# A change to a kernel

A Trainium2 kernel in raw Bass. Each change is traced through the code before it is run; then its result is given, and at the end why.

## The inputs

The reference program's inputs, by name, type and shape:

~~~text
x: float32 [32, 112, 256]
ctx_1024: float32 [32, 375, 256]
mask_BxS2_bk1: bool [32, 375]
L0_attn_q_a: float32 [16, 256, 64]
L0_attn_q_b: float32 [16, 64, 16]
L0_attn_k_a: float32 [16, 256, 64]
L0_attn_k_b: float32 [16, 64, 16]
L0_attn_v_w: float32 [256, 256]
L0_attn_v_b: float32 [256]
L0_attn_o_w: float32 [256, 256]
L0_attn_o_b: float32 [256]
L0_xattn_Wq: float32 [256, 512]
L0_xattn_Wkv: float32 [256, 1024]
L0_xattn_Wo: float32 [512, 256]
L0_xattn_ln_x_g: float32 [256]
L0_xattn_ln_x_b: float32 [256]
L0_xattn_ln_l_g: float32 [256]
L0_xattn_ln_l_b: float32 [256]
L0_xattn_ln_o_g: float32 [256]
L0_xattn_ln_o_b: float32 [256]
L0_ffn_router_w: float32 [256, 8]
L0_ffn_router_b: float32 [8]
L0_ffn_W1: float32 [8, 256, 128]
L0_ffn_b1: float32 [8, 128]
L0_ffn_W2: float32 [8, 128, 256]
L0_ffn_b2: float32 [8, 256]
L1_attn_W_DQ: float32 [256, 64]
L1_attn_W_UQ: float32 [64, 256]
L1_attn_W_QR: float32 [64, 128]
L1_attn_W_DKV: float32 [256, 64]
L1_attn_W_UK: float32 [64, 256]
L1_attn_W_UV: float32 [64, 256]
L1_attn_W_KR: float32 [256, 8]
L1_attn_W_O: float32 [256, 256]
L1_xattn_Wq: float32 [256, 256]
L1_xattn_Wk: float32 [256, 256]
L1_xattn_Wv: float32 [256, 256]
L1_xattn_Wo: float32 [256, 256]
L1_xattn_bo: float32 [256]
L1_ffn_wq: float32 [256, 256]
L1_ffn_wk: float32 [256, 256]
L1_ffn_wv: float32 [256, 256]
L1_ffn_wp: float32 [256, 256]
L1_ffn_wo: float32 [256, 256]
L1_ffn_ln1_g: float32 [256]
L1_ffn_ln1_b: float32 [256]
L1_ffn_ln2_g: float32 [256]
L1_ffn_ln2_b: float32 [256]
L1_ffn_sel_w: float32 [256, 32]
L1_ffn_keys: float32 [32, 256, 128]
L1_ffn_values: float32 [32, 128, 256]
~~~

## The kernel

This version passes the check below. Parts that the changes do not touch are left out, as marked.

~~~python
from contextlib import ExitStack
import numpy as np
import concourse.bass as bass
from concourse import mybir
F32 = mybir.dt.float32
U8 = mybir.dt.uint8
ACT = mybir.ActivationFunctionType
ALU = mybir.AluOpType
AX_X = mybir.AxisListType.X
P = 128
T = 112
D = 256
DC = D // P
H = 16
HD = D // H
SLOT = 32
HS = P // SLOT
HG = H // HS
S2 = 375
CC = 3
CK = S2 // CC
KQ = S2 + T
XH, XD = 8, 64
# ... lines 24 to 29 left out
BIG = 1.5e38
# ... lines 31 to 39 left out
TOKENS = 32 * T
TILES = TOKENS * K1 // P + E1 - 1
PADDED = TILES + 1
REGION = TOKENS
# ... lines 44 to 49 left out
def constants():
    c = np.zeros((P, TABLE_W), np.float32)
    def put(name, a):
# ... lines 53 to 60 left out
    put("keep0", np.tile(np.where(causal, BIG, -BIG), (1, HS)))
    put("keep1T", np.tile(np.where(causal.T, 80.0, -1e30), (1, HS)))
# ... lines 63 to 65 left out
    put("cosX", np.tile(np.cos(ang).T, (P // 8, 1)))
    put("sinX", np.concatenate([np.tile(-np.sin(ang).T, (8, 1)), np.tile(np.sin(ang).T, (8, 1))]))
# ... lines 68 to 89 left out
    put("slot0", np.tile(np.arange(E1) * REGION + 1, (P, 1)))
    put("reply", np.arange(T)[:, None] * K1 + (np.arange(4)[:, None] * T * K1 + np.arange(K1)[None, :]).reshape(1, -1))
    put("step", np.tile(np.arange(TOKENS // P) * P, (P, 1)))
    put("tile", np.tile(np.arange(PADDED), (P, 1)))
# ... lines 94 to 101 left out
    def __init__(self, eng, sem, once=None):
        self.eng, self.sem, self.once = eng, sem, once
# ... lines 104 to 143 left out
def at_least(eng, sem, n):
    if not isinstance(n, int) or n > 0:
        eng.wait_ge(sem, n)
# ... lines 147 to 168 left out
def decoder(nc, t):
    NB = t["x"].shape[0]
    whole = ExitStack()
    with whole:
# ... lines 173 to 183 left out
            def sem(name):
                sems.append(nc.alloc_semaphore(f"{tag}_{name}"))
                return sems[-1]
            return sb, psum, sem
        sb, _, _ = allocators(whole, "g")
        X = sb("residual", [P, NB, D])
        C = sb("constants", [P, CONST_W])
        half = sb("minus_half", [P, 4])
# ... lines 192 to 195 left out
        with ExitStack() as layer1:
# ... lines 197 to 200 left out
            W1, ahead = layer1_weights(nc, G, layer1)
# ... lines 202 to 216 left out
def load_layer0(nc, G, stack, background):
    t, NB = G["t"], G["NB"]
    sb, _, sem = G["alloc"](stack, "w0")
# ... lines 220 to 232 left out
    with ExitStack() as own:
        sbt, psum, sem = G["alloc"](own, "p0")
# ... lines 235 to 269 left out
        def _(pool):
            for n in ("q", "k"):
                pool.memset(low[n][1][:], 0.0).then_inc(low_zeroed, 1)
            pool.memset(G["half"][:], -0.5).then_inc(zeroed, 1)
# ... lines 274 to 312 left out
def frames(eng, NB, body, chain=None, ahead=AHEAD, behind=BEHIND, turns=2, unroll=None):
# ... lines 314 to 331 left out
def attention(nc, G, stack, cfg):
    NB, const = G["NB"], G["const"]
    plan = cfg.plan
    U = plan.units
    sb, psum, sem = G["alloc"](stack, cfg.tag)
    scores = [psum("scores0"), psum("scores1")]
# ... lines 338 to 344 left out
    top, minus_top = sb("top", [P, 2, nh]), sb("minus_top", [P, 2, nh])
# ... lines 346 to 353 left out
    scored, scores_free, maxed, tops_ready = sem("scored"), sem("scores_free"), sem("maxed"), sem("tops_ready")
    exped, turned, copied, valued = sem("exped"), sem("turned"), sem("copied"), sem("valued")
    inverse_ready = sem("inverse_ready")
    dve_chain, dve_once, pool_chain = sem("dve_chain"), sem("dve_once"), sem("pool_chain")
    wide_ready = sem("wide_ready")
    cfg.normed_ready = sem("normed_ready")
    cfg.scores_free, cfg.valued, cfg.wide_ready = scores_free, valued, wide_ready
# ... lines 361 to 388 left out
    def _(pe):
        cfg.pe_start(pe)
        def body(e, par):
            for s in range(U):
                if unit(e, s, 0):
                    b, u, n = unit(e, s, 0)
                    at_least(pe, scores_free if cfg.bounds else exped, n - 1)
                    cfg.pe_scores(pe, b, u, par, scores[u % 2]).then_inc(scored, 1)
                if unit(e, s, 2):
                    b, u, n = unit(e, s, 2)
                    pe.wait_ge(exped, n + 1)
# ... lines 400 to 403 left out
                    ins.then_inc(turned, 1)
# ... lines 405 to 417 left out
    def _(act):
        cfg.act_start(act)
        def body(e, par):
            for s in range(U):
                if unit(e, s, 2):
                    b, u, n = unit(e, s, 2)
                    act.wait_ge(turned, n + 1)
# ... lines 425 to 427 left out
                if unit(e, s, cfg.exp_lag):
# ... lines 429 to 440 left out
                    ins.then_inc(exped, 1)
                if s == 2 and not missing(e - 3):
                    act.wait_ge(inverse_ready, e - 3 + 1)
                    cfg.reuse(act, "spread", e - 3)
                    nc.scalar.activation(inverse_wide[0:T, :].rearrange("t (h r) -> t h r", h=U * nh),
                                         bc(inverse[0:T, :], 2, 4 * P // (U * nh)), ACT.Copy).then_inc(wide_ready, 1)
# ... lines 447 to 450 left out
    def _(dve):
        chain = Chain(dve, dve_chain, once=dve_once)
        cfg.dve_start(dve, chain)
        def body(e, par):
            for s in range(U):
                if unit(e, s, 0):
# ... lines 457 to 459 left out
                    dve.wait_ge(scored, n + 1)
# ... lines 461 to 464 left out
                    nc.vector.tensor_reduce(top[0:T, u % 2, :], hold if cfg.bounds else bank, AX_X,
                                            ALU.max).then_inc(maxed, 1)
                    dve.wait_ge(maxed, n + 1)
# ... lines 468 to 471 left out
                if s == 1 and not missing(e - 3):
                    b = e - 3
                    dve.wait_ge(exped, (b + 1) * U)
# ... lines 475 to 477 left out
class Flow:
    def __init__(self, banks, steps, bankless=("stats", "scale", "scores", "bound", "exp"), ahead=AHEAD, behind=BEHIND, turns=2, unroll=None):
        self.banks, self.names, self.bankless = banks, [name for name, _ in steps], bankless
        self.ahead, self.behind, self.turns, self.unroll = ahead, behind, turns, unroll
        self.age = dict(steps)
        self.order = [name for name in self.names if name not in bankless]
        self.n = len(self.order)
    def spot_of(self, name, b):
        return self.order.index(name), b + self.age[name]
class Timetable(Flow):
    def __init__(self, banks, steps, bankless, NB, turns, behind, grouped, until):
        super().__init__(banks, steps, bankless, ahead=NB, behind=behind, turns=turns)
        self.grouped, self.until, self.NB = grouped, until, NB
# ... lines 491 to 503 left out
    NB, plan = G["NB"], cfg.plan
    sb, psum, sem = G["alloc"](stack, cfg.tag)
    cfg.scores = psum("scores", (P, HS * 512))
# ... lines 507 to 514 left out
    last = max((NB - 1 + plan.age[name], c) for c, name in enumerate(plan.order))
# ... lines 516 to 550 left out
        self.stats, self.mv = sb(f"stats{tag}", [P, 6]), sb(f"mv{tag}", [P, 2])
        self.var, self.rstd = sb(f"var{tag}", [P, 1]), sb(f"rstd{tag}", [P, 1])
        self.var_ready, self.rstd_ready = sem(f"var_ready{tag}"), sem(f"rstd_ready{tag}")
class Phase:
    pairs = False
    bounds = True
    scale = 1.0
# ... lines 558 to 562 left out
        self.NB = G["NB"]
# ... lines 564 to 573 left out
    def allocate_norm(self, sb, sem, tag=""):
# ... lines 575 to 582 left out
        self.nc.gpsimd.tensor_tensor(n.rstd[0:T, :], n.var[0:T, :], self.G["half"][0:T, 0:1],
                                     ALU.pow).then_inc(n.rstd_ready, 1)
# ... lines 585 to 587 left out
    def end_pe(self, pe, name, b, par, c, e, wo):
        nc, ring = self.nc, self.ring
        bank = ring.claim(pe, c, e)
        if name == "spread":
            pe.wait_ge(self.wide_ready, b + 1)
# ... lines 593 to 627 left out
        last = {}
# ... lines 629 to 675 left out
class LatentAttention(Phase):
    tag = "x0"
    scale = XD ** -0.5 * XD ** -0.5
    def __init__(self, nc, G, W):
        super().__init__(nc, G, W)
        self.plan = Flow(4, [("s0", 2), ("s1", 2), ("heads0", 3), ("k0", 1), ("k1", 1), ("s2", 2), ("heads1", 3), ("q0", 1),
# ... lines 682 to 685 left out
                         bankless=("stats", "again", "scale", "finish", "s0", "s1", "s2", "s3", "n0", "n1", "n2", "n3"))
    def allocate(self, sb, sem):
# ... lines 688 to 701 left out
        self.top, self.minus_top = sb("top", [P, 2, 2]), sb("minus_top", [P, 2, 2])
# ... lines 703 to 710 left out
        self.scored, self.scores_free, self.tops_ready = sem("scored"), sem("scores_free"), sem("tops_ready")
        self.exped, self.inverse_ready, self.weighted = sem("exped"), sem("inverse_ready"), sem("weighted")
# ... lines 713 to 718 left out
    def pool_start(self, pool, chain):
        pool.memset(self.minus_one[:, :], -1.0).then_inc(self.power_ready, 1)
        pool.wait_ge(self.power_ready, 1)
        pool.memset(self.keep[:, S2:XK - 1], BIG).then_inc(self.set_up, 1)
        pool.memset(self.keep[:, XK - 1:XK], -BIG).then_inc(self.set_up, 1)
        pool.memset(self.kv[:, :, XK - 1:XK], 0.0).then_inc(self.set_up, 1)
    def pool(self, pool, name, b, par, chain):
# ... lines 726 to 728 left out
            self.nc.gpsimd.tensor_tensor(self.crstd[0:CK, :], self.cvar[0:CK, :], self.G["half"][0:CK, 0:CC],
                                         ALU.pow).then_inc(self.crstd_ready, 1)
# ... lines 731 to 734 left out
        elif name in ("n0", "n1", "n2", "n3"):
            m = int(name[1])
            pool.wait_ge(self.exped, b * XH + 2 * m + 2)
# ... lines 738 to 744 left out
    def pe(self, pe, name, b, par, c, body):
# ... lines 746 to 756 left out
        elif name in ("q0", "q1"):
# ... lines 758 to 765 left out
        elif name in ("k0", "k1", "k2", "k3"):
# ... lines 767 to 776 left out
        elif name in ("v0", "v1", "v2", "v3"):
# ... lines 778 to 783 left out
        elif name in ("s0", "s1", "s2", "s3"):
# ... lines 785 to 789 left out
            for i in range(2):
                half = slice(XD * i, XD * (i + 1))
# ... lines 792 to 794 left out
            ins.then_inc(self.scored, 1)
# ... lines 796 to 803 left out
        elif name in ("heads0", "heads1"):
            bank = ring.claim(pe, c, body)
            half = int(name[5])
# ... lines 807 to 827 left out
    def act(self, act, name, b, par, c, body):
# ... lines 829 to 840 left out
        elif name in ("q0", "q1"):
            half = slice(2 * int(name[1]), 2 * int(name[1]) + 2)
# ... lines 843 to 849 left out
        elif name in ("k0", "k1", "k2", "k3"):
            self.copy_out(act, c, body, self.k[par][:, int(name[1]), :], lambda bank: bank[:, 0:XK])
        elif name in ("v0", "v1", "v2", "v3"):
# ... lines 853 to 855 left out
        elif name in ("s0", "s1", "s2", "s3"):
            m = int(name[1])
            act.wait_ge(self.tops_ready, b * 4 + m + 1)
            for i in range(2):
                u = 2 * m + i
                nc.scalar.activation(self.probs[u % 6][0:T, :], self.held[m % 2][0:T, i, :], ACT.Exp, scale=self.scale,
                                     bias=self.minus_top[0:T, m % 2, i:i + 1],
                                     accum_out=self.sums[par][0:T, u:u + 1]).then_inc(self.exped, 1)
# ... lines 864 to 878 left out
    def dve(self, dve, name, b, par, c, body, chain):
# ... lines 880 to 892 left out
        elif name in ("s0", "s1", "s2", "s3"):
# ... lines 894 to 900 left out
            dve.wait_ge(self.scored, n + 1)
# ... lines 902 to 923 left out
        elif name in ("heads0", "heads1"):
            half = int(name[5])
# ... lines 926 to 935 left out
        elif name == "finish":
            project, at = self.plan.spot_of("project", b)
# ... lines 938 to 948 left out
    def load(b, par, before=None):
# ... lines 950 to 968 left out
class Streamed(Phase):
# ... lines 970 to 974 left out
    def pe_heads(self, pe, b, par, c, body):
        bank = self.ring.claim(pe, c, body)
        pe.wait_ge(self.exped, b + 1)
# ... lines 978 to 982 left out
    def pe_probs(self, pe, name, b, c, body):
        j = int(name[1])
        bank = self.ring.claim(pe, c, body)
        pe.wait_ge(self.exped, b + 1)
# ... lines 987 to 1044 left out
class CausalAttention(Streamed):
    tag = "a0"
    scale = HD ** -0.5
    def __init__(self, nc, G, W):
        super().__init__(nc, G, W)
        self.plan = Flow(4, [("stats", 0), ("scores", 2), ("f0", 3), ("k", 1), ("bound", 2), ("f1", 3), ("f2", 3), ("scale", 0),
                             ("top", 2), ("f3", 3), ("bias", 0), ("less", 2), ("onT", 4), ("q", 1), ("heads", 3), ("xT", 0),
                             ("v", 1), ("exp", 2), ("back", 3), ("project", 4)],
                         bankless=("stats", "scale", "bias", "scores", "bound", "top", "less", "exp"))
    def allocate(self, sb, sem):
# ... lines 1055 to 1057 left out
        self.xT = [sb(f"xT{i}", [P, DC, T]) for i in range(2)]
# ... lines 1059 to 1065 left out
        self.scored, self.bounded, self.topped = sem("scored"), sem("bounded"), sem("topped")
        self.lessened, self.exped = sem("lessened"), sem("exped")
# ... lines 1068 to 1082 left out
    def pe(self, pe, name, b, par, c, body):
# ... lines 1084 to 1086 left out
        elif name in ("q", "k"):
# ... lines 1088 to 1090 left out
        elif name == "scores":
# ... lines 1092 to 1100 left out
            ins.then_inc(self.scored, 1)
        elif name in ("f0", "f1", "f2", "f3"):
# ... lines 1103 to 1111 left out
    def act(self, act, name, b, par, c, body):
# ... lines 1113 to 1128 left out
        elif name == "exp":
            act.wait_ge(self.lessened, b + 1)
            self.reuse(act, "f3", b)
            nc.scalar.activation(self.probs[0:T, :, :], self.held[0:T, :, :], ACT.Exp, scale=self.scale).then_inc(self.exped, 1)
        elif name in ("f0", "f1", "f2", "f3"):
# ... lines 1134 to 1143 left out
    def dve(self, dve, name, b, par, c, body, chain):
# ... lines 1145 to 1155 left out
        elif name == "bound":
            dve.wait_ge(self.scored, b + 1)
            at_least(dve, self.exped, b)
            nc.vector.scalar_tensor_tensor(
                self.held[0:T, :, :].rearrange("t (j i) k -> t j (i k)", j=HS),
                self.scores[0:T, :].rearrange("t (j c) -> t j c", c=512)[:, :, 0:4 * T], -BIG,
                bc(self.const("keep0", T), 1, HS), ALU.max, ALU.min).then_inc(self.bounded, 1)
        elif name == "top":
            dve.wait_ge(self.bounded, b + 1)
            nc.vector.tensor_reduce(self.tops[0:T, :], self.held[0:T, :, :], AX_X, ALU.max).then_inc(self.topped, 1)
# ... lines 1166 to 1174 left out
class RotaryAttention(Streamed):
    tag = "a1"
    scale = 24 ** -0.5
    def __init__(self, nc, G, W):
        super().__init__(nc, G, W)
        self.plan = Flow(4, [("stats", 0), ("scores", 2), ("q", 1), ("turnk", 1), ("onT", 4), ("scale", 0), ("heads", 3),
                             ("bound", 2), ("kc", 1), ("xT", 0), ("turnq", 1), ("v", 1), ("c", 0), ("kr", 0), ("exp", 2),
                             ("project", 4), ("back", 3)])
    def allocate(self, sb, sem):
        self.norm = self.allocate_norm(sb, sem)
        self.allocate_end(sb, sem)
        self.xn, self.xT = sb("xn", [P, D]), sb("xT", [P, DC, T])
        self.c, self.kr, self.q_raw = sb("c", [P, T]), sb("kr", [P, T]), sb("q_raw", [P, HG, T])
        self.q_plain, self.q_turned = sb("q_plain", [P, HG, T]), sb("q_turned", [P, HG, T])
        self.kr_plain, self.kr_turned = sb("kr_plain", [P, T]), sb("kr_turned", [P, T])
        self.q = [sb(f"q{i}", [P, HG, T]) for i in range(2)]
        self.k = [sb(f"k{i}", [P, HG, T]) for i in range(2)]
        self.v = [sb(f"v{i}", [P, H, SLOT]) for i in range(2)]
        self.clipped = sb("clipped", [P, HS, HG * T])
        self.probsT = [sb(f"probsT{i}", [P, HS, HG * T]) for i in range(2)]
        self.xn_ready, self.q_ready = sem("xn_ready"), sem("q_ready")
        self.set_up, self.scored, self.clipped_ready, self.exped = sem("set_up"), sem("scored"), sem("clipped_ready"), sem("exped")
# ... lines 1197 to 1200 left out
    def pool(self, pool, name, b, par, chain):
        if name == "stats":
            self.norm_power(pool, self.norm, b)
    def pe(self, pe, name, b, par, c, body):
        nc, ring, W = self.nc, self.ring, self.W
        if name == "scores":
# ... lines 1207 to 1209 left out
            for g in range(HG):
                for a in range(HS):
                    slot = slice(SLOT * a, SLOT * (a + 1))
                    ins = nc.tensor.matmul(self.scores[0:T, 512 * a + g * T:512 * a + (g + 1) * T],
                                           self.k[par][slot, g, :], self.q[par][slot, g, :], start=True, stop=True)
            ins.then_inc(self.scored, 1)
        elif name == "xT":
            self.pe_transpose(pe, name, b, c, body, self.xn, self.xn_ready, b + 1)
        elif name in ("c", "kr"):
# ... lines 1219 to 1225 left out
        elif name in ("q", "kc"):
# ... lines 1227 to 1229 left out
            for g in range(HG):
# ... lines 1231 to 1233 left out
        elif name in ("turnq", "turnk"):
# ... lines 1235 to 1245 left out
        elif name == "onT":
# ... lines 1247 to 1253 left out
        elif name == "project":
            self.pe_project(pe, b, c, body, W["ao"])
    def act(self, act, name, b, par, c, body):
        if name == "xT":
            self.copy_out(act, c, body, self.xT[:].rearrange("p f t -> p (f t)"), lambda bank: bank[:, 0:DC * T])
        elif name in ("c", "kr"):
# ... lines 1260 to 1262 left out
        elif name == "q":
            self.copy_out(act, c, body, self.q_raw[:].rearrange("p g t -> p (g t)"), lambda bank: bank[:, 0:HG * T])
        elif name == "v":
            if isinstance(b, int) and b == 0:
# ... lines 1267 to 1269 left out
        elif name == "exp":
            act.wait_ge(self.clipped_ready, b + 1)
            self.nc.scalar.activation(self.probsT[par][0:T, :, :], self.clipped[0:T, :, :], ACT.Exp,
                                      scale=self.scale).then_inc(self.exped, 1)
        elif name == "heads":
            self.act_heads(act, b, c, body)
        elif name == "onT":
            self.act_onT(act, b, c, body)
    def dve(self, dve, name, b, par, c, body, chain):
        nc, ring, X, const = self.nc, self.ring, self.X, self.const
        if name == "stats":
            self.norm_stats(self.norm, X[0:T, b, :], chain)
        elif name == "scale":
            self.reuse(dve, "xT", b)
            self.norm_scale(dve, self.norm, b, self.xn[0:T, :], X[0:T, b, :]).then_inc(self.xn_ready, 1)
            if isinstance(b, int) and b == 0:
                for i in range(2):
                    nc.vector.memset(self.v[i][:], 1.0).then_inc(self.set_up, 1)
        elif name == "bound":
            dve.wait_ge(self.scored, b + 1)
            at_least(dve, self.exped, b)
            nc.vector.scalar_tensor_tensor(self.clipped[0:T, :, :],
                                           self.scores[0:T, :].rearrange("t (a c) -> t a c", c=512)[:, :, 0:HG * T], -80.0,
                                           bc(const("keep1T", T), 1, HS), ALU.max, ALU.min).then_inc(self.clipped_ready, 1)
        elif name == "turnq":
            bank = ring.take(dve, c, body)
            chain.link(nc.vector.tensor_tensor(self.q_plain[:], self.q_raw[:], bc(const("cosA"), 1, HG), ALU.mult))
            ring.freed(nc.vector.tensor_tensor(self.q_turned[:], bank[:, 0:HG * T].rearrange("p (g t) -> p g t", g=HG),
                                               bc(const("sinA"), 1, HG), ALU.mult), c)
# ... lines 1299 to 1307 left out
        elif name == "kc":
            bank = ring.take(dve, c, body)
            ring.freed(nc.vector.tensor_tensor(self.k[par][:], bank[:, 0:HG * T].rearrange("p (g t) -> p g t", g=HG),
                                               bc(self.kr_turned[:, :], 1, HG), ALU.add), c)
        elif name == "back":
            self.dve_back(dve, b, c, body, chain)
        elif name == "project":
            self.dve_project(dve, b, c, body)
class ContextAttention(Streamed):
    tag = "x1"
# ... lines 1318 to 1329 stand in the diff
        N = self.plan.turns
        self.ctx = [sb(f"ctx{i}", [P, CC, D]) for i in range(N)]
        self.ctxT = [sb(f"ctxT{i}", [P, DC, S2]) for i in range(N)]
        self.xn, self.xT = sb("xn", [P, D]), sb("xT", [P, DC, T])
        self.kq_raw, self.kq_swapped = sb("kq_raw", [P, DC, KQ]), sb("kq_swapped", [P, DC, KQ])
        self.kq_part, self.kq = sb("kq_part", [P, DC, KQ]), sb("kq", [P, DC, KQ])
        self.slots = [sb(f"slots{i}", [P, HG, KQ]) for i in range(N)]
        self.v = [sb(f"v{i}", [P, CC, H, SLOT]) for i in range(N)]
        self.top, self.top_wide = sb("top", [P, HG, HS]), sb("top_wide", [P, HG, P])
        self.q = sb("q", [P, HG, T])
# ... lines 1340 to 1346 stand in the diff
        NB, ctx = self.NB, self.G["t"]["ctx_1024"]
        def load(b, par):
            sp.dma_start(self.ctx[par][0:CK, :, :],
                         ctx[b].rearrange("(c p) d -> p c d", p=CK)).then_inc(self.ctx_loaded, 16)
        def place(b, par):
            sp.wait_ge(self.place_ready, b + 1)
            for half in range(2):
                self.place_half(sp, half, par)
        def body(e, par):
            N = self.plan.turns
            if not isinstance(e, int) or e + 1 < NB:
                self.ready(sp, "ctx0", e)
                load(e + 1, (par + 1) % N)
            if not isinstance(e, int) or 0 <= e - 1 < NB:
                place(e - 1, (par - 1) % N)
        load(0, 0)
        frames(sp, NB - 1, body, ahead=self.plan.ahead - 1, behind=self.plan.behind + 1,
               turns=self.plan.turns, unroll=self.plan.unroll)
# ... lines 1365 to 1370 left out
    def place_half(self, eng, half, par):
        for r in range(2):
            for a in range(HS):
                src = 64 * half + 8 * (HS * r + a)
                dst = SLOT * a + 8 * half
                eng.dma_start(self.slots[par][dst:dst + 8, r::2, :], self.kq[src:src + 8, :, :]).then_inc(self.slotted, 16)
    def set_up_tiles(self, pool):
        gp = self.nc.gpsimd
        for i in range(self.plan.turns):
            gp.tensor_copy(self.slots[i][:, :, 0:S2], bc(bc(self.const("row16"), 1, HG)[:, :, 0], 2, S2)).then_inc(self.set_up, 1)
            gp.memset(self.slots[i][:, :, S2:KQ], 0.0).then_inc(self.set_up, 1)
            gp.memset(self.v[i][:], 1.0).then_inc(self.set_up, 1)
        gp.memset(self.top_wide[:], 0.0).then_inc(self.set_up, 1)
    def pool(self, pool, name, b, par, chain):
        if name == "stats":
            self.norm_power(pool, self.norm, b)
            if isinstance(b, int) and b == 0:
                self.set_up_tiles(pool)
        elif name == "rope":
            pool.wait_ge(self.turned, b + 1)
            if isinstance(b, int) and b == 0:
                pool.wait_ge(self.set_up, 3 * self.plan.turns + 1)
            if not isinstance(b, int) or b > 2:
                pool.wait_ge(self.flipped_ready, CC * (b - 2))
            pool.sem_inc(self.place_ready, 1)
# ... lines 1396 to 1413 stand in the diff
            for g in range(HG):
                ins = nc.tensor.transpose(bank[:, g * T:(g + 1) * T], self.top_wide[0:T, g, :],
                                          self.const("ident", T)[:, 0:T])
            ring.filled(ins, c)
        elif name[0:2] == "tr":
            i = int(name[2])
            if i == 0:
                self.ready(pe, "put", b)
            self.bank_free(pe, name, b)
            for g in range(HG):
                for a in range(HS):
                    slot = slice(SLOT * a, SLOT * (a + 1))
                    ins = nc.tensor.matmul(self.scores[0:CK, 512 * a + g * T:512 * a + (g + 1) * T],
                                           slots[slot, g, i * CK:(i + 1) * CK], self.q[slot, g, :], start=True, stop=True)
            ins.then_inc(self.flipped_ready, 1)
        elif name in ("ctx0", "ctx1"):
# ... lines 1430 to 1433 left out
            for i in range(CC):
# ... lines 1435 to 1441 left out
        elif name in ("k0", "k1"):
            bank = ring.claim(pe, c, body)
            g = int(name[1])
            if g == 0:
                self.ready_all(pe, ("ctx0", "ctx1"), b, c)
            for f in range(DC):
                ins = nc.tensor.matmul(bank[:, 0:S2], W["ck"][:, f, g * P:(g + 1) * P], self.ctxT[par][:, f, :],
                                       start=(f == 0), stop=(f == DC - 1))
            ring.filled(ins, c)
        elif name in ("v0", "v1", "v2"):
            i = int(name[1])
            self.pe_rows(pe, c, body, self.ctxT[par][:, :, i * CK:(i + 1) * CK], W["cv"], CK)
        elif name in ("headsA", "headsB"):
            bank = ring.claim(pe, c, body)
            pe.wait_ge(self.exped, (b + 1) * CC)
            if name == "headsA":
                self.ready_all(pe, ("v0", "v1", "v2"), b, c)
            first = 0 if name == "headsA" else 2
            for g in range(2):
                for i in range(CC):
                    for a in range(HS):
                        h = HS * (first + g) + a
                        ins = nc.tensor.matmul(bank[SLOT * a:SLOT * (a + 1), g * T:(g + 1) * T], self.v[par][0:CK, i, h, :],
                                               self.probsT[0:CK, i, a, (first + g) * T:(first + g + 1) * T],
                                               start=(i == 0), stop=(i == CC - 1))
            ring.filled(ins, c)
        elif name in ("back0", "back1"):
            bank = ring.claim(pe, c, body)
            first = 2 * int(name[4])
            self.ready(pe, "headsB" if first else "headsA", b)
# ... lines 1472 to 1475 left out
        elif name == "onT":
            bank = ring.claim(pe, c, body)
            self.ready_all(pe, ("back0", "back1"), b, c)
# ... lines 1479 to 1481 left out
                                          self.const("ident", T)[:, 0:T])
            ring.filled(ins, c)
        elif name == "project":
            self.pe_project(pe, b, c, body, W["co"])
    def act(self, act, name, b, par, c, body):
        if name in ("ctx0", "ctx1"):
            self.copy_out(act, c, body, self.ctxT[par][:, int(name[3]), :], lambda bank: bank[:, 0:S2])
        elif name == "xT":
            self.copy_out(act, c, body, self.xT[:].rearrange("p f t -> p (f t)"), lambda bank: bank[:, 0:DC * T])
        elif name == "q":
            at_least(act, self.turned, b)
            self.copy_out(act, c, body, self.kq_raw[:, :, S2:KQ], lambda bank: bank[:, 0:DC * T].rearrange("p (g t) -> p g t", g=DC))
        elif name in ("k0", "k1"):
            self.copy_out(act, c, body, self.kq_raw[:, int(name[1]), 0:S2], lambda bank: bank[:, 0:S2])
            if name == "k1":
                self.ready_all(act, ("q", "k0", "k1"), b)
                for i in range(2):
                    act.dma_start(self.kq_swapped[64 * i:64 * (i + 1), :, :],
                                  self.kq_raw[64 * (1 - i):64 * (2 - i), :, :]).then_inc(self.swapped, 16)
        elif name in ("v0", "v1", "v2"):
            if isinstance(b, int) and b == 0:
                act.wait_ge(self.set_up, 3 * self.plan.turns + 1)
            self.copy_out(act, c, body, self.v[par][0:CK, int(name[1]), :, 0:HD],
                          lambda bank: bank[0:CK, 0:D].rearrange("t (h d) -> t h d", h=H))
        elif name[0:2] == "tr":
            i = int(name[2])
            act.wait_ge(self.flipped_ready, b * CC + i + 1)
            if i == 0:
                self.reuse(act, "headsB", b)
            self.nc.scalar.activation(self.probsT[0:CK, i, :, :],
                                      self.scores[0:CK, :].rearrange("t (a c) -> t a c", c=512)[:, :, 0:HG * T], ACT.Exp,
                                      scale=self.scale).then_inc(self.exped, 1)
        elif name in ("headsA", "headsB"):
            first = 0 if name == "headsA" else 2
            self.reuse(act, "back1" if first else "back0", b)
            self.copy_out(act, c, body, self.heads_raw[:, first * T:(first + 2) * T], lambda bank: bank[:, 0:2 * T])
# ... lines 1518 to 1538 stand in the diff
            self.norm_stats(self.norm, X[0:T, b, :], chain)
        elif name == "scale":
# ... lines 1541 to 1556 stand in the diff
        elif name == "rope":
            self.ready_all(dve, ("q", "k0", "k1"), b)
            nc.vector.tensor_tensor(self.kq_part[:], self.kq_raw[:], bc(const("cosX"), 1, DC), ALU.mult)
            dve.wait_ge(self.swapped, 32 * (b + 1))
            at_least(dve, self.slotted, 256 * b)
            chain.link(nc.vector.tensor_tensor(self.kq[:], self.kq_swapped[:], bc(const("sinX"), 1, DC), ALU.mult))
            nc.vector.tensor_tensor(self.kq[:], self.kq[:], self.kq_part[:], ALU.add).then_inc(self.turned, 1)
        elif name == "put":
            bank = ring.take(dve, c, body)
            at_least(dve, self.flipped_ready, b * CC)
            ring.freed(nc.vector.tensor_tensor(self.q[:], bank[:, 0:HG * T].rearrange("p (g t) -> p g t", g=HG),
                                               self.slots[par][:, :, S2:KQ], ALU.add), c)
        elif name in ("back0", "back1"):
# ... lines 1570 to 1574 left out
            if k == 0:
                self.reuse(dve, "onT", b)
            ring.freed(nc.vector.tensor_tensor(self.normed[0:T, 8 * k:8 * (k + 1), :], out[:, :, 0:HD], bc(sums, 2, HD),
                                               ALU.mult), c)
        elif name == "project":
            dve.wait_ge(self.x_biased, b + 1)
            self.dve_project(dve, b, c, body)
class Dispatch:
# ... lines 1583 to 1604 left out
        self.xT = [W1[n][:, 0:Q * T] for n in ("aq", "akc")]
# ... lines 1606 to 1612 left out
    def allocate(self, phase, sb, sem):
# ... lines 1614 to 1617 left out
        self.stats, self.mv = sb("gstats", [P, Q, 6]), sb("gmv", [P, Q, 2])
# ... lines 1619 to 1642 left out
    def pool(self, pool, name, b):
        gp = self.nc.gpsimd
        if name == "gpow":
            pool.wait_ge(self.var_ready, b // 4 + 1)
            gp.tensor_tensor(self.rstd[0:T, :], self.var[0:T, :], self.G["half"][0:T, 0:self.Q], ALU.pow).then_inc(self.rstd_ready, 1)
# ... lines 1648 to 1704 left out
    def dve(self, dve, name, b, c, chain):
        nc, ring, phase, Q, E, K = self.nc, self.phase.ring, self.phase, self.Q, E1, K1
        S, g = self.G["S2"], b // Q
# ... lines 1708 to 1711 left out
        if name == "gstats":
            phase.ready(dve, "project", b)
            nc.vector.bn_stats(self.stats[0:T, b % Q, :], S[0:T, b, :]).then_inc(self.measured, 1)
# ... lines 1715 to 1763 left out
        elif name == "choose3":
# ... lines 1765 to 1767 left out
            if b == self.CHOSEN - 1:
                dve.wait_ge(self.matched, g + 1)
                nc.vector.tensor_reduce(self.gate[0:T, :, :], match[0:T], AX_X, ALU.add).then_inc(self.matched, 1)
        elif name == "tag":
# ... lines 1772 to 1775 left out
            nc.vector.tensor_reduce(to[:, :, D + 1], self.match[0:T, b % Q, :, :], AX_X, ALU.add).then_inc(self.tagged, 1)
class RelativeAttention(Streamed):
    tag = "r1"
    scale = HD ** -0.5
    def __init__(self, nc, G, W):
        super().__init__(nc, G, W)
        self.dispatch = G["dispatch"]
        self.plan = Timetable(4, [("stats", 0), ("q", 1), ("scores", 3), ("gs0", 12), ("add", 3), ("scale", 0), ("f0", 4),
# ... lines 1784 to 1789 left out
                                bankless=("stats", "scale", "again", "scores", "add", "top", "less", "exp", "pos0", "pos1", "copy0", "copy1",
# ... lines 1791 to 1793 left out
    def allocate(self, sb, sem):
# ... lines 1795 to 1799 left out
        self.xn, self.xT = sb("xn", [P, D]), [sb(f"xT{i}", [P, DC, T]) for i in range(N)]
# ... lines 1801 to 1814 left out
        self.xn_ready, self.set_up, self.scored, self.added = sem("xn_ready"), sem("set_up"), sem("scored"), sem("added")
        self.topped, self.lessened, self.exped = sem("topped"), sem("lessened"), sem("exped")
# ... lines 1817 to 1856 left out
            gp.tensor_tensor(self.rstd2[0:T, :], self.square[0:T, :], self.G["half"][0:T, 0:1],
                             ALU.pow).then_inc(self.rstd2_ready, 1)
        elif name in ("copy0", "copy1"):
# ... lines 1860 to 1865 left out
        elif name in Dispatch.POOL:
            self.dispatch.pool(pool, name, b)
    def pe(self, pe, name, b, par, c, body):
# ... lines 1869 to 1871 left out
        elif name in ("q", "k"):
# ... lines 1873 to 1875 left out
        elif name == "scores":
            self.ready(pe, "k", b)
            pe.wait_ge(self.positioned[1], b + 2 if not isinstance(b, int) else min(b + 2, self.NB))
# ... lines 1879 to 1886 left out
            ins.then_inc(self.scored, 1)
        elif name in ("pos0", "pos1"):
# ... lines 1889 to 1902 left out
        elif name in ("f0", "f1", "f2", "f3"):
# ... lines 1904 to 1912 left out
        elif name in Dispatch.PE:
            self.dispatch.pe(pe, name, b, c)
    def act(self, act, name, b, par, c, body):
# ... lines 1916 to 1925 left out
        elif name == "v":
            if isinstance(b, int) and b == 0:
                act.wait_ge(self.set_up, self.plan.turns)
            self.copy_out(act, c, body, self.v[par][0:T, :, 0:HD],
                          lambda bank: bank[0:T, 0:D].rearrange("t (h d) -> t h d", h=H))
        elif name in ("copy0", "copy1"):
# ... lines 1932 to 1937 left out
        elif name == "exp":
            act.wait_ge(self.lessened, b + 1)
            self.reuse(act, "f3", b)
            nc.scalar.activation(self.probs[0:T, :, :], self.biased[0:T, :, :], ACT.Exp, scale=self.scale).then_inc(self.exped, 1)
        elif name in ("f0", "f1", "f2", "f3"):
# ... lines 1943 to 1947 left out
        elif name in Dispatch.ACT:
            self.dispatch.act(act, name, b, c)
    def dve(self, dve, name, b, par, c, body, chain):
        nc, ring, X, S = self.nc, self.ring, self.X, self.G["S2"]
# ... lines 1952 to 1968 left out
        elif name == "add":
            dve.wait_ge(self.scored, b + 1)
# ... lines 1971 to 1976 left out
        elif name == "top":
            dve.wait_ge(self.added, b + 1)
            nc.vector.tensor_reduce(self.tops[0:T, :], self.biased[0:T, :, :], AX_X, ALU.max).then_inc(self.topped, 1)
# ... lines 1980 to 1988 left out
        elif name in Dispatch.DVE:
# ... lines 1990 to 1992 left out
    sb, _, sem = G["alloc"](stack, "w1")
# ... lines 1994 to 2028 left out
    sb, _, sem = G["alloc"](stack, f"e{layer}")
# ... lines 2030 to 2033 left out
        M.update(b1=sb("b1", [P, E]), b2=sb("b2", [E, D]), rb=sb("rb", [P, E]))
# ... lines 2035 to 2037 left out
        M.update(ln=sb("ln", [P, 2, DC]))
# ... lines 2039 to 2051 left out
def experts(nc, G, M, W1, ahead):
    layer, E = M["layer"], M["E"]
    K = (2, 4)[layer]
    NB, X, const = G["NB"], G["X"], G["const"]
# ... lines 2056 to 2058 left out
    with ExitStack() as stack:
        sb, psum, sem = G["alloc"](stack, f"m{layer}")
# ... lines 2061 to 2066 left out
        stats, mv = sb("stats", [P, Q, 6]), sb("mv", [P, Q, 2])
        var, rstd = sb("var", [P, Q]), sb("rstd", [P, Q])
        xn = sb("xn", [P, Q, D])
        xT = [sb(f"xT{i}", [P, DC, Q * T]) for i in range(2)]
# ... lines 2071 to 2127 left out
                    nc.gpsimd.tensor_tensor(rstd[0:T, :], var[0:T, :], G["half"][0:T, 0:Q],
                                            ALU.pow).then_inc(rstd_ready, 1)
            driver(pool, piece, lambda c, par, e: None)
        @block.tensor
        def _(pe):
# ... lines 2133 to 2199 left out
            pe.wait_ge(ahead["loaded"], 16 * len(ahead["loads"]))
# ... lines 2201 to 2344 left out
def routed_experts(nc, G, layer1, W1):
    t, NB, X, S, const = G["t"], G["NB"], G["X"], G["S2"], G["const"]
# ... lines 2347 to 2353 left out
    with ExitStack() as stack:
        sb, psum, sem = G["alloc"](stack, "m1")
# ... lines 2356 to 2358 left out
        xn, xT = sb("xn", [P, Q, D]), sb("xT", [P, DC, Q * T])
        stats = sb("stats", [P, Q, 6])
# ... lines 2361 to 2380 left out
        turned, xT_ready, routed, score_ready = sem("turned"), sem("xT_ready"), sem("routed"), sem("score_ready")
        chosen, ranked, copied, tagged = sem("chosen"), sem("ranked"), sem("copied"), sem("tagged")
        sent = [sem(f"sent{i}") for i in range(ROOM)]
        counted, tiled, ended, listed, placed, tabled = (sem(n) for n in ("counted", "tiled", "ended", "listed", "placed", "tabled"))
# ... lines 2385 to 2428 left out
        def _(pool):
# ... lines 2430 to 2433 left out
            def power():
                pool.wait_ge(var_ready, 1)
                nc.gpsimd.tensor_tensor(rstd[0:T, :], var[0:T, :], G["half"][0:T, 0:Q], ALU.pow).then_inc(rstd_ready, 1)
# ... lines 2437 to 2452 left out
        def _(pe):
# ... lines 2454 to 2462 left out
            for f in range(DC):
# ... lines 2464 to 2466 left out
                ins.then_inc(turned, 1)
# ... lines 2468 to 2517 left out
        def _(act):
# ... lines 2519 to 2526 left out
            for f in range(DC):
                act.wait_ge(turned, f + 1)
# ... lines 2529 to 2693 left out
~~~

## The check

Each version is built for the chip and then run in the instruction-level simulator with its race detector on. The run must end, and the outputs must be finite and agree with the reference within bounds. A version can fail by a data race, a semaphore race, a deadlock, NaN or inf, wrong values, a read of memory that it has not written, or a refusal by the build. The simulator fills memory that was never written with NaN and refuses most reads of bytes that still belong to an earlier tile.

## Change 1, to the kernel above

~~~diff
--- before.py
+++ after.py
@@ -1318,12 +1318,13 @@
     scale = HD ** -0.5
     def __init__(self, nc, G, W):
         super().__init__(nc, G, W)
-        self.plan = Flow(4, [("g0", 3), ("headsB", 5), ("back0", 5), ("tr0", 4), ("q", 1), ("k0", 1), ("g1", 3), ("k1", 1),
-                             ("back1", 5), ("stats", 0), ("tr1", 4), ("v0", 2), ("v1", 2), ("g2", 3), ("v2", 2), ("onT", 5),
-                             ("scale", 0), ("ctx0", 0), ("rope", 1), ("tr2", 4), ("project", 5), ("ctx1", 0), ("g3", 3), ("xT", 0),
-                             ("headsA", 4), ("put", 3)],
-                         bankless=("tr0", "tr1", "tr2", "g0", "g1", "g2", "g3", "rope", "stats", "scale"), ahead=8, behind=5, turns=3,
-                         unroll=12)
+        self.plan = Flow(4, [("g0", 3), ("h0", 3), ("headsB", 5), ("g1", 3), ("h1", 3), ("k0", 1), ("stats", 0),
+                             ("tr0", 4), ("v0", 2), ("scale", 0), ("q", 1), ("tr1", 4), ("back0", 5), ("back1", 5),
+                             ("k1", 1), ("g2", 3), ("h2", 3), ("onT", 5), ("ctx0", 0), ("g3", 3), ("ctx1", 0), ("h3", 3),
+                             ("xT", 0), ("v1", 2), ("rope", 1), ("tr2", 4), ("v2", 2), ("put", 3), ("project", 5),
+                             ("headsA", 4)],
+                         bankless=("tr0", "tr1", "tr2", "g0", "h0", "g1", "h1", "g2", "h2", "g3", "h3", "rope", "stats", "scale"),
+                         ahead=8, behind=5, turns=3, unroll=12)
     def allocate(self, sb, sem):
         self.norm = self.allocate_norm(sb, sem)
         self.allocate_end(sb, sem)
@@ -1340,7 +1341,8 @@
         self.probsT = sb("probsT", [P, CC, HS, HG * T])
         self.ctx_loaded, self.swapped, self.slotted = sem("ctx_loaded"), sem("swapped"), sem("slotted")
         self.xn_ready, self.x_biased, self.turned, self.set_up = sem("xn_ready"), sem("x_biased"), sem("turned"), sem("set_up")
-        self.scored, self.maxed, self.wide_ready = sem("scored"), sem("maxed"), sem("wide_ready")
+        self.wide_ready = sem("wide_ready")
+        self.scored, self.maxed = [sem(f"scored{i}") for i in range(2)], [sem(f"maxed{i}") for i in range(2)]
         self.flipped_ready, self.exped = sem("flipped_ready"), sem("exped")
         self.place_ready = sem("place_ready")
     def sync(self, sp):
@@ -1396,18 +1398,18 @@
     def pe(self, pe, name, b, par, c, body):
         nc, ring, W = self.nc, self.ring, self.W
         slots = self.slots[par]
-        if name in ("g0", "g1", "g2", "g3"):
-            g = int(name[1])
-            if g == 0:
+        if name in ("g0", "g1", "g2", "g3", "h0", "h1", "h2", "h3"):
+            g, half = int(name[1]), "gh".index(name[0])
+            if name == "g0":
                 pe.wait_ge(self.slotted, 256 * (b + 1))
                 if isinstance(b, int) and b == 0:
                     pe.wait_ge(self.set_up, 3 * self.plan.turns + 1)
             self.bank_free(pe, name, b)
-            for a in range(HS):
+            for a in range(2 * half, 2 * half + 2):
                 slot = slice(SLOT * a, SLOT * (a + 1))
                 ins = nc.tensor.matmul(self.scores[0:T, 512 * a:512 * a + S2], slots[slot, g, S2:KQ], slots[slot, g, 0:S2],
                                        start=True, stop=True)
-            ins.then_inc(self.scored, 1)
+            ins.then_inc(self.scored[half], 1)
         elif name == "put":
             bank = ring.claim(pe, c, body)
             pe.wait_ge(self.wide_ready, b + 1)
@@ -1518,21 +1520,16 @@
         elif name == "onT":
             self.act_onT(act, b, c, body)
     def bank_free(self, pe, name, b):
-        if name[0] == "g":
+        if name[0] in "gh":
             g = int(name[1])
-            at_least(pe, self.maxed, b * HG + g)
-            if g > 0:
-                at_least(pe, self.exped, (b - 1) * CC + g)
-            else:
-                at_least(pe, self.exped, (b - 1) * CC)
+            at_least(pe, self.maxed["gh".index(name[0])], b * HG + g)
+            at_least(pe, self.exped, (b - 1) * CC + (2 if g > 1 else 0))
         else:
             i = int(name[2])
             at_least(pe, self.exped, b * CC + i)
-            if isinstance(b, int):
-                n = min((b + 1) * HG + i + 1, self.NB * HG)
-                pe.wait_ge(self.maxed, n)
-            else:
-                pe.wait_ge(self.maxed, (b + 1) * HG + i + 1)
+            n = (b + 1) * HG + (HG if i == 2 else 2)
+            for half in range(2):
+                pe.wait_ge(self.maxed[half], min(n, self.NB * HG) if isinstance(b, int) else n)
     def dve(self, dve, name, b, par, c, body, chain):
         nc, ring, X, const = self.nc, self.ring, self.X, self.const
         if name == "stats":
@@ -1541,16 +1538,17 @@
             self.reuse(dve, "xT", b)
             self.norm_scale(dve, self.norm, b, self.xn[0:T, :], X[0:T, b, :]).then_inc(self.xn_ready, 1)
             nc.vector.tensor_tensor(X[0:T, b, :], X[0:T, b, :], self.W["cb"][0:T, :], ALU.add).then_inc(self.x_biased, 1)
-        elif name in ("g0", "g1", "g2", "g3"):
-            g = int(name[1])
-            dve.wait_ge(self.scored, b * HG + g + 1)
-            nc.vector.tensor_reduce(self.top[0:T, g, :],
-                                    self.scores[0:T, :].rearrange("t (a c) -> t a c", c=512)[:, :, 0:S2], AX_X,
-                                    ALU.max).then_inc(self.maxed, 1)
-            if g == HG - 1:
+        elif name in ("g0", "g1", "g2", "g3", "h0", "h1", "h2", "h3"):
+            g, half = int(name[1]), "gh".index(name[0])
+            dve.wait_ge(self.scored[half], b * HG + g + 1)
+            nc.vector.tensor_reduce(self.top[0:T, g, 2 * half:2 * half + 2],
+                                    self.scores[0:T, 1024 * half:1024 * (half + 1)].rearrange("t (a c) -> t a c", c=512)[:, :, 0:S2],
+                                    AX_X, ALU.max).then_inc(self.maxed[half], 1)
+            if name == "h3":
                 if isinstance(b, int) and b == 0:
                     dve.wait_ge(self.set_up, 3 * self.plan.turns + 1)
-                dve.wait_ge(self.maxed, b * HG + HG)
+                for half in range(2):
+                    dve.wait_ge(self.maxed[half], b * HG + HG)
                 self.reuse(dve, "put", b)
                 wide = self.top_wide[0:T, :, :].rearrange("t g (a s) -> t g a s", s=SLOT)[:, :, :, HD]
                 nc.vector.tensor_scalar(wide, self.top[0:T, :, :], -1.0, None, ALU.mult).then_inc(self.wide_ready, 1)
~~~

### Trace

1. Hunks in the diff's order.
- The plan splits each score piece g0..g3 into g (age 3) and h (age 3) and reorders the other names. k0, formerly after q, now stands before it. The new names are bankless.
- `scored` and `maxed` become lists of two semaphores.
- The PE pieces issue two matmuls each: a = 0,1 into banks 0,1 of `self.scores` for g, and a = 2,3 into banks 2,3 for h.
- `bank_free` has new counts.
- The DVE pieces reduce two banks each into `top[:, g, 2*half:2*half+2]`. h3 builds `top_wide`.

2. Shapes. `self.scores[0:T, 1024*half:1024*(half+1)]` viewed with c=512 gives a = 2, and `[:, :, 0:S2]` gives [112, 2, 375], reduced to [112, 2]. The output slice is [112, 2]. There is one PSUM input, read by VectorE, which is legal. The g half touches banks 0,1 and the h half banks 2,3, so PE may write h0 while DVE reduces g0 without sharing a bank. `for half in range(2)` in h3 rebinds `half`, but only after its last use.

3. Score bank order in frame e, with b = e-3: g0 h0 g1 h1 (b), tr0 tr1 (b-1), g2 h2 g3 h3 (b), tr2 (b-1).
- g0 needs all exps through b-2, which is (b-1)*3. The code waits for that.
- g2 needs tr0 and tr1 of b-1, which is (b-1)*3+2, as written. g1 and g3 need no more.
- tr0 of b' = b-1 needs g0 and g1 of b to be reduced, 4b+2. `(b'+1)*HG + 2` is that, on both semaphores. tr2 waits for 4b+4.
- Last block b' = NB-1: `min(n, NB*HG)` holds it at the total.
- First frame: b = 0 gives negative exp counts, which `at_least` skips.
- Between halves of one name, maxed[half] >= 4b+g covers the previous reduce of the same two banks.
PSUM reuse is therefore ordered in ramp, steady state and tail.

4. Semaphore counts. Each `scored[half]` receives one increment per piece, and DVE waits for b*4+g+1. `maxed[half]` receives one per reduce. h3 waits for both at 4b+4 before `tensor_scalar` reads `top`, so that same-engine read-after-write is fenced.

5. Ring. The bankful order is headsB 0, k0 1, v0 2, q 3, back0 4, back1 5, k1 6, onT 7, ctx0 8, ctx1 9, xT 10, v1 11, v2 12, put 13, project 14, headsA 15. That makes sixteen, as before, so the period stays a multiple of 4 banks. Ring banks and four score banks make 8.

6. Single-buffered tiles against the new order.
- `self.q`: put(b) waits for `flipped_ready` >= 3b, and tr2(b-1) stands before put in the same frame. No cycle arises.
- `probsT`: headsB(e-5) is at the frame's start, before tr0(e-4).
- `v[par]`: headsB(b) in frame b+5 comes before v0(b+3), with PE order between them.
- `heads_raw`: back0(e-5) comes before headsA(e-4), and back1 comes after headsB.
- `self.xT`: q(e-1) comes before xT(e).
- Pool rope at b waits for tr2(b-3), later in its own frame, but tr2 needs nothing from that Pool piece. Slots are not overwritten early.

7. `kq_raw` has one buffer. ACT writes it in q, k0 and k1. DVE rope reads it in `nc.vector.tensor_tensor(self.kq_part[:], self.kq_raw[:], ...)`. Two DMAs issued in k1 also read it, `self.kq_raw[64 * (1 - i):64 * (2 - i), :, :]`, and they count on `swapped`. The only printed guard against reuse is in q: `at_least(act, self.turned, b)`. The k0 branch is a bare `copy_out` into `self.kq_raw[:, 0, 0:S2]`. With q before k0, ACT queue order put that guard ahead of all three writes. Now k0(b) is issued on ACT before it. Does something else order k0(b) behind rope(b-1)?

8. Middle frame e, b = e-1. PE reaches k0 after g1(e-3), whose `bank_free` waits for maxed[0] >= 4(e-3)+1. That is the DVE reduce for g0 in frame e, which stands after rope(b-1) of frame e-1 on the in-order DVE queue. Before its last op, rope has waited for `swapped` >= 32*b, so the DMA reads have finished too. The fill of k0 follows on PE, and ACT waits for it. The steady state is ordered transitively, and so is frame 3, where g0(0) and g1(0) already run.

9. Frame 2, b = 1. The g and h pieces have b = -1 and are absent, as are put, heads, back and project. The ring users in frame 1 are k0(0), q(0), k1(0), ctx0(1), ctx1(1) and xT(1), all emptied by ACT. On DVE, rope(0) is in frame 1 after scale(1). Of DVE's signals, xT(1) on PE waits only for `xn_ready` from scale(1), before rope(0). PE then issues k0(1), waiting for ctx0(1) and ctx1(1), which are ACT copies, and a bank that an ACT piece freed last. Nothing on that path needs `turned` >= 1 or `swapped` >= 32.

10. Following ACT: after k1(0) it issues the two swap DMAs, copies ctx0(1), ctx1(1) and xT(1), then writes `kq_raw[:, 0, 0:375]` for k0(1). The DMAs were only issued; the Trainium skill's DMA page says the full completion count is what shows their data has landed, and ACT has not waited for it. DVE's `kq_part` multiply reads the same columns with no edge to this write either. The `at_least(act, self.turned, 1)` of q(1) comes two ring places later. The ring's `claim` and its handling of absent pieces are left out. Only an increment by DVE for an absent put, placed behind rope, could supply an order, and none is printed.

11. Could the ready tests inside k1 help? `self.ready_all(act, ("q", "k0", "k1"), b)` concerns ACT's own copies for the same b and comes after k0. The sync queue's ctx load waits for ctx0(e), so it does not tie rope(0) to k0(1).

12. Weighing. The half-bank split and its counts hold on every trip. The fault is the reordering: k0(1) overwrites `kq_raw` while the swap DMAs and rope(0) of block 0 may still read it, with no semaphore path in the second frame. A detector of unordered accesses should meet this early in this phase, before any value is compared. The forecast is a data race, with the unseen ring code as the remaining doubt.

Verdict before the run: it fails with a data race (chance of passing: 17 in 100).

### Result

The version failed with a data race.

~~~text
RaceCondition: Single-core race (core 0)
WRITE(x1_kq_raw) without proper synchronization with prior op READ(x1_kq_raw) that updates x1_swapped to 16, but this WRITE only waited on x1_swapped >= 0 since its last clear or decrement (477 increments before that are not counted). The prior op is SDMA packets on HWDGE queue of Activation (qActDynamicHW) engines 0,1,2,3,4,5,6,7,8,9,10,11,12,13,14,15 (#42 on engine 0).
Prior Instruction I-12635 : ACT DMACopy wait:S[x1_ring_free2]>=6 out=[dt.float32@x1_kq_swapped_set:[[974, 64], [1, 974]]] in=[dt.float32@x1_kq_raw_set+62336:[[974, 64], [1, 974]]] queue=qActDynamicHW mode=Copy oob_is_err=True cce_op=AluOpType.bypass single_packet=False ant_dge_precooked=False  update:S[x1_swapped]+=16
Current Instruction I-12644 : ACT Activation wait:S[x1_ring_full1]>=9 out=[dt.float32@x1_kq_raw_set:[[974, 128], [1, 375]]] in=[dt.float32@x1_ring1_set:[[512, 128], [1, 375]], 0, 1, 0] func=ActivationFunctionType.Copy  update:S[x1_ring_free1]++1
~~~

## Trying a fix

Steps 7 to 10 found it: I-12644 is k0(1) writing 375 columns of x1_kq_raw, while I-12635, a swap DMA of k1(0), may still read them; ACT counted x1_swapped >= 0. The repair must give k0 the `turned` wait that now comes only in q.

~~~diff
--- before.py
+++ after.py
@@ -1495,4 +1495,6 @@
             self.copy_out(act, c, body, self.kq_raw[:, :, S2:KQ], lambda bank: bank[:, 0:DC * T].rearrange("p (g t) -> p g t", g=DC))
         elif name in ("k0", "k1"):
+            if name == "k0":
+                at_least(act, self.turned, b)
             self.copy_out(act, c, body, self.kq_raw[:, int(name[1]), 0:S2], lambda bank: bank[:, 0:S2])
             if name == "k1":
~~~

rope(b-1) waits for 32*b on `swapped` before its last op raises `turned` to b, so k0(b) then follows both swap DMAs and the multiply. q and k1 come later on ACT. The earlier wait adds no visible cycle: rope(b-1) stands in frame b and needs nothing of frame b+1. A fault hidden behind the first, in the left-out ring code or in the new order, remains the main risk. Chance of passing: 87 in 100.

The patched version passed the check.

The pass confirms that `turned` orders k0 behind the swap DMAs and finds no deadlock in the new order; the patched version was not run on a chip. The patch cures the fault and keeps the whole change. The new wait holds k0(b) until rope(b-1) has done its last add, which comes after the last read of `kq_raw`. From frame 3 on, the order of step 8 already held k0(b) behind that add, so the wait adds an order only for k0(1). The wait left in q is now redundant.

## Why change 1 failed

The passing kernel's plan put q before k0 and k1, so the guard `at_least(act, self.turned, b)` in q covered all three writes through the in-order ACT queue.

The rule comes from the DMA page of the Trainium skill: only the full completion count shows that a transfer is done. A chip is exposed too, since no wait holds the overwrite back until the DMA has read; whether timing would hide it is not run.

The trace in hindsight. Steps 7 to 10 decided it, and they hold. Step 12's "second frame" is frame 2 of step 9, the third counted from frame 0. Recounted: k0 is ring place 1 of 16, so four uses of bank 1 per frame make k0(1) the ninth, matching `x1_ring_full1` >= 9. That suggests that absent pieces still count in the ring.

The doubt in step 10 about the left-out `claim` and absent pieces is settled: they supply no order that the checker accepts. Step 5's eight banks and step 6's reuse orders lean on left-out lines. The pass of the patched version found no fault in the half-bank split of steps 3 and 4. The race of the `kq_part` multiply with the same write, in step 10, is not named by the message; the patched version orders it too.

To carry over. When a schedule is reordered, list each reused buffer whose reuse wait stands in only one of its writers, and check that this writer still comes first, or that another order covers the writers now ahead of it. Do it for the second block as well, where pieces of greater age that order the steady state are still absent.
